# A change to a kernel

A Trainium2 kernel in Tile for eight cores. Each change is traced through the code before it is run; then its result is given, and at the end why.

## The inputs

From the reference program:

~~~python
kernel_name = 'mk_sandwich_d1_jaxref_r4_da796e'
~~~

The reference program's inputs, by name, type and shape, before any split over the cores:

~~~text
L0_attn_x: bfloat16 [8, 512, 512]
L0_attn_w_attn: bfloat16 [512, 1536]
L0_attn_b_attn: bfloat16 [1536]
L0_attn_w_proj: bfloat16 [512, 512]
L0_attn_b_proj: bfloat16 [512]
L0_ffn_w_fc: bfloat16 [2048, 512]
L0_ffn_w_proj: bfloat16 [512, 2048]
~~~

## The kernel

This version passes the check below.

~~~python
from contextlib import ExitStack
from concourse import mybir, bass
from concourse.libnrt import PhysicalAddress, get_dma_mask_from_physical, logical_to_physical_core_id
BF = mybir.dt.bfloat16
F32 = mybir.dt.float32
I32 = mybir.dt.int32
ACT = mybir.ActivationFunctionType
ALU = mybir.AluOpType
AX = mybir.AxisListType
ET = mybir.EngineType
T, E, H, HD, F = 512, 512, 16, 32, 2048
NT = T // 128
NE = E // 128
BUSY = (ET.PE, ET.Activation, ET.DVE, ET.Pool)
GROUPS = [list(range(8))]
ROOT_E = 22.625
V_SCALE = ROOT_E / E ** 0.5
def input_shard_spec():
    a = ("core_a", "core_b", "hbm")
    return {
        "L0_attn_x": (a, None, None),
        "L0_ffn_w_fc": (a, None),
        "L0_ffn_w_proj": (None, a),
    }
def kernel(tc, ins, outs):
    nc = tc.nc
    out = outs[0]
    V, S, G, PE = nc.vector, nc.scalar, nc.gpsimd, nc.tensor
    with ExitStack() as es:
        sb = es.enter_context(tc.sbuf_pool(name="sb", bufs=1))
        wk = es.enter_context(tc.sbuf_pool(name="wk", bufs=3))
        ps = es.enter_context(tc.psum_pool(name="ps", bufs=1))
        xin = ins["L0_attn_x"][0].rearrange("(i p) e -> p i e", p=128)
        wa = ins["L0_attn_w_attn"].rearrange("(c p) (w e) -> p c w e", p=128, w=3)
        x = [sb.tile([128, E], BF, name=f"x{i}") for i in range(NT)]
        wqk = [sb.tile([128, NE, 2, 256], BF, name=f"wqk{k}") for k in range(2)]
        wfc = sb.tile([128, 2, E], BF, name="wfc")
        wpj = sb.tile([128, NE, 256], BF, name="wpj")
        wv = sb.tile([128, NE, E], BF, name="wv")
        wo = sb.tile([128, NE, E], BF, name="wo")
        nc.sync.dma_start(out=x[0][:], in_=xin[:, 0, :])
        nc.scalar.dma_start(out=x[1][:], in_=xin[:, 1, :])
        nc.sync.dma_start(out=wqk[0][:, :, 0, :], in_=wa[:, :, 0, 0:256])
        nc.scalar.dma_start(out=wqk[0][:, :, 1, :], in_=wa[:, :, 1, 0:256])
        nc.sync.dma_start(out=wfc[:], in_=ins["L0_ffn_w_fc"].rearrange("(q p) d -> p q d", p=128))
        nc.sync.dma_start(out=wpj[:], in_=ins["L0_ffn_w_proj"].rearrange("(c p) h -> p c h", p=128))
        nc.sync.dma_start(out=wv[:], in_=wa[:, :, 2, :])
        nc.sync.dma_start(out=x[2][:], in_=xin[:, 2, :])
        nc.sync.dma_start(out=x[3][:], in_=xin[:, 3, :])
        nc.sync.dma_start(out=wqk[1][:, :, 0, :], in_=wa[:, :, 0, 256:512])
        nc.sync.dma_start(out=wqk[1][:, :, 1, :], in_=wa[:, :, 1, 256:512])
        nc.sync.dma_start(out=wo[:], in_=ins["L0_attn_w_proj"].rearrange("(c p) e -> p c e", p=128))
        ba = ins["L0_attn_b_attn"]
        bv = sb.tile([128, E], BF, name="bv")
        bqk_r = sb.tile([8, 128], BF, name="bqk_r")
        bo = sb.tile([1, E], BF, name="bo")
        es.enter_context(tc.manual_schedule(engines={ET.PE, ET.Activation, ET.DVE, ET.Pool}))
        wsrc = sb.tile([128, 512], BF, name="wsrc")
        V.memset(wsrc[:], 0.0)
        ident = sb.tile([128, 128], BF, name="ident")
        G.memset(ident[:], 0.0)
        G.affine_select(ident[:], ident[:], [[-1, 128]], ALU.not_equal, 1.0, base=0, channel_multiplier=1)
        nhalf = sb.tile([128, 8], F32, name="nhalf")
        G.memset(nhalf[:], -0.5)
        G.dma_start(out=bqk_r[:], in_=ba[0:1024].rearrange("(g p) -> g p", p=128))
        ones_f = sb.tile([128, 128], F32, name="ones_f")
        ones_b = sb.tile([128, 128], BF, name="ones_b")
        vaug = sb.tile([128, NT, H, HD + 1], BF, name="vaug")
        hT = [sb.tile([128, 16, 128], BF, name=f"hT{j}") for j in range(NT)]
        warm = ps.tile([128, 512], F32, name="warm", tag="mm", bufs=2)
        for _ in range(10):
            PE.matmul(warm[:], lhsT=wsrc[:, 0:128], rhs=wsrc[:], start=True, stop=True)
        def rsqrt(dst, src):
            G.tensor_tensor(dst, src, nhalf[:, 0:src.shape[-1]], ALU.pow)
        def transpose4(src4):
            t = ps.tile([128, 4, 128], BF, name="tp", tag="av", bufs=2)
            for c in range(4):
                PE.transpose(t[:, c, :], src4(c), ident[:])
            return t
        xnT = sb.tile([128, NE, T], BF, name="xnT")
        mv = sb.tile([128, NT, 2], F32, name="mv1")
        ve = sb.tile([128, NT], F32, name="ve1")
        r1 = [sb.tile([128, 1], F32, name=f"r1_{k}") for k in range(NT)]
        sums = sb.tile([128, 2], F32, name="sums")
        junk = sb.tile([128, 1024], BF, name="junk")
        xn = {}
        def ln_stats(i):
            st = wk.tile([128, 6], F32, name="st")
            V.bn_stats(st[:], x[i][:])
            V.bn_aggr(mv[:, i, :], st[:])
            V.tensor_scalar(ve[:, i:i + 1], mv[:, i, 1:2], 1e-5, None, ALU.add)
            rsqrt(r1[i][:], ve[:, i:i + 1])
        def ln_stats_act(i):
            S.activation(junk[:, 0:E], x[i][:], ACT.Copy, accum_out=sums[:, 0:1])
            S.activation(junk[:, 0:E], x[i][:], ACT.Square, accum_out=sums[:, 1:2])
        def ln_stats_act2(i):
            V.tensor_scalar(mv[:, i, 0:1], sums[:, 0:1], 1.0 / E, None, ALU.mult)
            m2 = wk.tile([128, 1], F32, name="m2")
            V.scalar_tensor_tensor(m2[:], mv[:, i, 0:1], 1.0, mv[:, i, 0:1], ALU.mult, ALU.mult)
            V.tensor_scalar(mv[:, i, 1:2], sums[:, 1:2], 1.0 / E, 1e-5, ALU.mult, ALU.add)
            V.tensor_tensor(ve[:, i:i + 1], mv[:, i, 1:2], m2[:], ALU.subtract)
            rsqrt(r1[i][:], ve[:, i:i + 1])
        def ln_apply(i):
            xn[i] = wk.tile([128, E], BF, name="xn", bufs=4)
            V.tensor_scalar(xn[i][:], x[i][:], mv[:, i, 0:1], r1[i][:], ALU.subtract, ALU.mult)
        def x_T(i, copy):
            t = transpose4(lambda c: xn[i][:, c * 128:(c + 1) * 128])
            copy(xnT[:, :, i * 128:(i + 1) * 128], t[:])
        def v_proj(i):
            p = ps.tile([128, E], F32, name="mm", tag="mm", bufs=2)
            for c in range(NE):
                PE.matmul(p[:], lhsT=xnT[:, c, i * 128:(i + 1) * 128], rhs=wv[:, c, :], start=c == 0, stop=c == NE - 1)
            V.scalar_tensor_tensor(vaug[:, i, :, 0:HD], p[:].rearrange("p (h d) -> p h d", d=HD), V_SCALE,
                                   bv[:].rearrange("p (h d) -> p h d", d=HD), ALU.mult, ALU.add)
        asum = sb.tile([128, 2], F32, name="asum")
        every_s = sb.tile([128, 8, 2], F32, name="every_s")
        bqk = sb.tile([128, 4, 2], F32, name="bqk")
        w1r = sb.tile([128, NE, 256], BF, name="w1r")
        w2r = sb.tile([128, 2, E], BF, name="w2r")
        ln_stats_act(1)
        ln_stats(0)
        ln_stats_act2(1)
        ln_apply(0)
        ln_apply(1)
        G.dma_start(out=bv[:], in_=ba[1024:1536].partition_broadcast(128))
        G.dma_start(out=bo[:], in_=ins["L0_attn_b_proj"][:].rearrange("(o e) -> o e", o=1))
        G.memset(vaug[:, :, :, HD:HD + 1], ROOT_E)
        G.memset(ones_f[:], 1.0)
        G.memset(ones_b[:], 1.0)
        x_T(0, S.copy)
        x_T(1, S.copy)
        tb = ps.tile([128, 8], BF, name="tb", tag="mm", bufs=2)
        PE.transpose(tb[:], bqk_r[:], ident[0:8, 0:8])
        V.tensor_copy(bqk[:], tb[:].rearrange("p (w g) -> p g w", w=2))
        S.activation(junk[:], wfc[:].rearrange("p c o -> p (c o)"), ACT.Abs, accum_out=asum[:, 0:1])
        S.activation(junk[:], wpj[:].rearrange("p c o -> p (c o)"), ACT.Abs, accum_out=asum[:, 1:2])
        with tc.collective(replica_groups=GROUPS, shared_outs=[every_s[:]], sems=1) as cc:
            cc.remote_dma_broadcast_einops(every_s[:], asum[:], remote_sem=cc.sems[0], repeat="R p f -> S p R f")
            cc.wait_inc(cc.sems[0], 16, acquire=[every_s[:]])
        qk = [sb.tile([128, 4, 2, 256], BF, name=f"qk{k}") for k in range(2)]
        O = [sb.tile([128, 2, E], BF, name=f"O{j}") for j in range(2)]
        ri_all = sb.tile([128, 16, 2, 2], F32, name="ri_all")
        def qk_proj(half, g):
            p = ps.tile([128, 2, 256], F32, name="mm", tag="mm", bufs=2)
            for which in range(2):
                w = wqk[g // 2][:, :, which, (g % 2) * 128:(g % 2 + 1) * 128]
                for c in range(NE):
                    PE.matmul(p[:, which, :], lhsT=w[:, c, :], rhs=xnT[:, c, half * 256:half * 256 + 256], start=c == 0, stop=c == NE - 1)
            V.tensor_tensor(qk[half][:, g], p[:], bqk[:, g, :].unsqueeze(2).to_broadcast([128, 2, 256]), ALU.add)
        class Unit:
            def __init__(self, g, pr, half):
                self.g, self.pr, self.half = g, pr, half
                self.q0 = half * 256
                tiles = [(i, max(self.q0, i * 128)) for i in range(2 * half + 2)]
                self.chunks = [tiles] if half == 0 else [tiles[0:2], tiles[2:4]]
                self.pt = {}
            def scores(self, n):
                g, pr, q0 = self.g, self.pr, self.q0
                ch = self.chunks[n]
                sc = ps.tile([128, 2, 512], F32, name="sc", tag="sc", bufs=2)
                p = wk.tile([128, 2, 512], BF, name="pt", bufs=6)
                off = 0
                for i, t0 in ch:
                    w = q0 + 256 - t0
                    for hh in range(2):
                        a = 32 * (2 * pr + hh)
                        PE.matmul(sc[:, hh, off:off + w], lhsT=qk[i // 2][a:a + 32, g, 1, (i % 2) * 128:(i % 2 + 1) * 128],
                                  rhs=qk[self.half][a:a + 32, g, 0, t0 - q0:256], start=True, stop=True, tile_position=(a, 0))
                    self.pt[i] = (p, off, t0)
                    off += w
                S.activation(p[:, :, 0:off], sc[:, :, 0:off], ACT.Exp)
                for i, t0 in ch:
                    if i * 128 >= q0:
                        o = self.pt[i][1]
                        G.affine_select(p[:, :, o:o + 128], p[:, :, o:o + 128], [[0, 2], [1, 128]], ALU.is_ge, 0.0, base=0, channel_multiplier=-1)
            def values(self):
                g, pr, half = self.g, self.pr, self.half
                bank = ps.tile([128, 512], F32, name="av", tag="av", bufs=2)
                av = bank[:, 0:4 * HD + 4].rearrange("p (j h d) -> p j h d", j=2, h=2)
                for _ in range(2):
                    PE.matmul(bank[:, 256:512], lhsT=wsrc[:, 0:128], rhs=wsrc[:, 0:256], start=True, stop=True)
                for jj in range(2):
                    j = 2 * half + jj
                    for hh in range(2):
                        for i in range(j + 1):
                            p, o, t0 = self.pt[i]
                            o += j * 128 - t0
                            PE.matmul(av[:, jj, hh, :], lhsT=p[:, hh, o:o + 128], rhs=vaug[:, i, 4 * g + 2 * pr + hh, :], start=i == 0, stop=i == j)
                ri = ri_all[:, half * 8 + 2 * g + pr]
                V.reciprocal(ri, av[:, :, :, HD])
                c0 = 128 * g + 64 * pr
                V.tensor_tensor(O[half][:, :, c0:c0 + 64].rearrange("p j (h d) -> p j h d", d=HD), av[:, :, :, 0:HD],
                                ri.unsqueeze(3).to_broadcast([128, 2, 2, HD]), ALU.mult)
        cnt = sb.tile([128, 1], F32, name="cnt")
        flag = sb.tile([1, 1], I32, name="flag")
        def count_safe():
            lo = wk.tile([128, 64], F32, name="lo", bufs=1)
            f = ri_all[:].rearrange("p u j h -> p (u j h)")
            V.tensor_scalar(lo[:], f, 2.0 ** -60, None, ALU.is_gt)
            V.scalar_tensor_tensor(lo[:], f, 2.0 ** 60, lo[:], ALU.is_lt, ALU.mult, accum_out=cnt[:])
        def set_flag():
            n = ps.tile([1, 1], F32, name="n", tag="av", bufs=2)
            PE.matmul(n[:], lhsT=cnt[:], rhs=ones_f[:, 0:1], start=True, stop=True)
            V.tensor_scalar(flag[:], n[:], 64.0 * 128 + 0.5, None, ALU.is_lt)
        def attention_true_max():
            for h in range(H):
                g, a = h // 4, 32 * (h % 4)
                for j in range(NT):
                    w = (j + 1) * 128
                    sc = ps.tile([128, 2, 512], F32, name="sc", tag="sc", bufs=2)
                    for i in range(j + 1):
                        PE.matmul(sc[:, 0, i * 128:(i + 1) * 128], lhsT=qk[j // 2][a:a + 32, g, 0, (j % 2) * 128:(j % 2 + 1) * 128],
                                  rhs=qk[i // 2][a:a + 32, g, 1, (i % 2) * 128:(i % 2 + 1) * 128], start=True, stop=True, tile_position=(a, 0))
                    s = wk.tile([128, E], F32, name="zz", bufs=2)
                    V.tensor_copy(s[:, 0:w], sc[:, 0, 0:w])
                    G.affine_select(s[:, w - 128:w], s[:, w - 128:w], [[-1, 128]], ALU.is_ge, -3e38, base=0, channel_multiplier=1)
                    nm = wk.tile([128, 1], F32, name="nmu")
                    V.tensor_reduce(nm[:], s[:, 0:w], axis=AX.X, op=ALU.max)
                    V.tensor_scalar(nm[:], nm[:], -1.0, None, ALU.mult)
                    p = wk.tile([128, 2, 512], BF, name="pt", bufs=6)
                    S.activation(p[:, 0, 0:w], s[:, 0:w], ACT.Exp, bias=nm[:])
                    t = ps.tile([128, 4, 128], BF, name="tp", tag="av", bufs=2)
                    for i in range(j + 1):
                        PE.transpose(t[:, i, :], p[:, 0, i * 128:(i + 1) * 128], ident[:])
                    V.tensor_copy(p[:, 1, 0:w], t[:].rearrange("p i t -> p (i t)")[:, 0:w])
                    av = ps.tile([128, HD + 1], F32, name="av1", tag="av", bufs=2)
                    for i in range(j + 1):
                        PE.matmul(av[:], lhsT=p[:, 1, i * 128:(i + 1) * 128], rhs=vaug[:, i, h, :], start=i == 0, stop=i == j)
                    ri = wk.tile([128, 1], F32, name="mu2")
                    V.reciprocal(ri[:], av[:, HD:HD + 1])
                    V.tensor_scalar(O[j // 2][:, j % 2, h * HD:(h + 1) * HD], av[:, 0:HD], ri[:], None, ALU.mult)
        gam = sb.tile([128, 2], F32, name="gam")
        thr = sb.tile([128, 2], F32, name="thr")
        nthr = sb.tile([128, 2], F32, name="nthr")
        w1m = sb.tile([128, 1024], BF, name="w1m")
        w2m = sb.tile([128, 1024], BF, name="w2m")
        csm = sb.tile([128, 4], F32, name="csm")
        w1T = sb.tile([128, 8, 1024], BF, name="w1T")
        w2T = sb.tile([128, 8, 1024], BF, name="w2T")
        cs8 = sb.tile([128, 8, 4], F32, name="cs8")
        csb = sb.tile([128, E], F32, name="csb")
        def w_transposes(n):
            if n < 2:
                t = transpose4(lambda c: wfc[:, n, c * 128:(c + 1) * 128])
                V.tensor_copy(w1r[:, :, n * 128:(n + 1) * 128], t[:])
            else:
                q = n - 2
                t = transpose4(lambda c: wpj[:, c, q * 128:(q + 1) * 128])
                V.tensor_copy(w2r[:, q, :].rearrange("p (c o) -> p c o", o=128), t[:])
        def gammas():
            tot = sb.tile([128, 2], F32, name="tot")
            V.tensor_reduce(tot[:], every_s[:].rearrange("p r f -> p f r"), axis=AX.X, op=ALU.add)
            pg = ps.tile([128, 2], F32, name="pg", tag="av", bufs=2)
            PE.matmul(pg[:], lhsT=ones_f[:], rhs=tot[:], start=True, stop=True)
            V.tensor_scalar(gam[:], pg[:], 1.0 / (F * E), None, ALU.mult)
            V.tensor_scalar(thr[:], gam[:], 1e-6, 0.5, ALU.add, ALU.mult)
            V.tensor_scalar(nthr[:], thr[:], -1.0, None, ALU.mult)
        def ternary(k, src, dst):
            f = src[:].rearrange("p c o -> p (c o)")
            lt = wk.tile([128, 1024], BF, name="lt", bufs=1)
            V.tensor_scalar(lt[:], f, nthr[:, k:k + 1], None, ALU.is_lt)
            V.scalar_tensor_tensor(dst[:], f, thr[:, k:k + 1], lt[:], ALU.is_gt, ALU.subtract)
        def my_colsum():
            pc = ps.tile([128, 4], F32, name="pc", tag="av", bufs=2)
            for c in range(4):
                for q in range(2):
                    PE.matmul(pc[:, c:c + 1], lhsT=w2m[:, q * 512 + c * 128:q * 512 + c * 128 + 128], rhs=ones_b[:, 0:1], start=q == 0, stop=q == 1)
            V.tensor_copy(csm[:], pc[:])
        def colsum():
            cs = sb.tile([128, 4], F32, name="cs")
            V.tensor_reduce(cs[:], cs8[:].rearrange("p r c -> p c r"), axis=AX.X, op=ALU.add)
            dg = sb.tile([128, 4, 128], F32, name="dg")
            pcs = ps.tile([128, E], F32, name="pcs", tag="mm", bufs=2)
            for c in range(4):
                V.tensor_scalar(dg[:, c, :], ident[:], cs[:, c:c + 1], None, ALU.mult)
                PE.matmul(pcs[:, c * 128:(c + 1) * 128], lhsT=ones_f[:], rhs=dg[:, c, :], start=True, stop=True)
            V.tensor_copy(csb[:], pcs[:])
        x1 = [sb.tile([128, E], F32, name=f"x1_{j}") for j in range(NT)]
        mr = [sb.tile([128, 1], F32, name=f"mr{j}") for j in range(NT)]
        x2 = [sb.tile([128, E], BF, name=f"x2_{j}") for j in range(NT)]
        x2T = [sb.tile([128, NE, 128], BF, name=f"x2T{j}") for j in range(NT)]
        def stats(src):
            st = wk.tile([128, 6], F32, name="st")
            V.bn_stats(st[:], src)
            m = wk.tile([128, 2], F32, name="m")
            V.bn_aggr(m[:], st[:])
            return m
        def bridge(j, tag="mm"):
            t = transpose4(lambda c: O[j // 2][:, j % 2, c * 128:(c + 1) * 128])
            oT = wk.tile([128, NE, 128], BF, name="oT")
            V.tensor_copy(oT[:], t[:])
            yield
            p = ps.tile([128, E], F32, name="mm", tag=tag, bufs=2)
            for c in range(NE):
                PE.matmul(p[:], lhsT=oT[:, c, :], rhs=wo[:, c, :], start=c == 0, stop=False)
            PE.matmul(p[:], lhsT=ones_b[0:1, :], rhs=bo[:], start=False, stop=True)
            m = stats(p[:])
            v = wk.tile([128, 1], F32, name="v")
            V.tensor_scalar(v[:], m[:, 1:2], 1e-5, None, ALU.add)
            r = wk.tile([128, 1], F32, name="r")
            rsqrt(r[:], v[:])
            yield
            V.scalar_tensor_tensor(x1[j][:], p[:], r[:], x[j][:], ALU.mult, ALU.add)
            V.tensor_tensor(mr[j][:], m[:, 0:1], r[:], ALU.mult)
            m = stats(x1[j][:])
            v = wk.tile([128, 1], F32, name="v")
            V.tensor_scalar(v[:], m[:, 1:2], 1.0 + 1e-6, 1e-11, ALU.mult, ALU.add)
            r = wk.tile([128, 1], F32, name="r")
            rsqrt(r[:], v[:])
            yield
            V.tensor_scalar(x2[j][:], x1[j][:], m[:, 0:1], r[:], ALU.subtract, ALU.mult)
            yield
            t = transpose4(lambda c: x2[j][:, c * 128:(c + 1) * 128])
            V.tensor_copy(x2T[j][:], t[:])
            yield
        w1v = w1T[:].rearrange("p r (c q o) -> p r c q o", c=NE, q=2)
        w2v = w2T[:].rearrange("p r (q o) -> p r q o", q=2)
        res = [sb.tile([128, E], BF, name=f"res{j}") for j in range(NT)]
        h2 = {}
        def ffn1(j, half):
            if half == 0 and j not in h2:
                h2[j] = wk.tile([128, 16, 128], BF, name="h2", bufs=2)
            sc = ps.tile([128, 2, 512], F32, name="sc", tag="sc", bufs=2)
            for kk in range(8):
                k = half * 8 + kk
                for c in range(NE):
                    PE.matmul(sc[:, kk // 4, (kk % 4) * 128:(kk % 4 + 1) * 128], lhsT=w1v[:, k // 2, c, k % 2, :], rhs=x2T[j][:, c, :],
                              start=c == 0, stop=c == NE - 1)
            S.activation(hT[j][:, half * 8:half * 8 + 8, :], sc[:].rearrange("p b (k t) -> p (b k) t", t=128), ACT.Gelu, scale=gam[:, 0:1])
        def squares(j):
            for half in range(2):
                h = hT[j][:, half * 8:half * 8 + 8, :]
                V.tensor_tensor(h2[j][:, half * 8:half * 8 + 8, :], h, h, ALU.mult)
        acc = {}
        def sums(j):
            gr = ps.tile([128, 2], F32, name="gr", tag="av", bufs=2)
            for n, src in ((0, hT[j]), (1, h2[j])):
                for k in range(16):
                    PE.matmul(gr[:, n:n + 1], lhsT=src[:, k, :], rhs=ones_b[:, 0:1], start=k == 0, stop=k == 15)
            acc[j, 0] = gr
        def product(j):
            if (j, 1) not in acc:
                acc[j, 1] = ps.tile([128, E], F32, name="mm", tag="mm", bufs=2)
            for k in range(16):
                PE.matmul(acc[j, 1][:], lhsT=hT[j][:, k, :], rhs=w2v[:, k // 2, k % 2, :], start=k == 0, stop=k == 15)
        def finish(j):
            gr, p = acc[j, 0], acc[j, 1]
            nmu = wk.tile([128, 1], F32, name="nmu")
            V.tensor_scalar(nmu[:], gr[:, 0:1], -1.0 / F, None, ALU.mult)
            mu2 = wk.tile([128, 1], F32, name="mu2")
            V.tensor_scalar(mu2[:], nmu[:], nmu[:], -1e-6, ALU.mult, ALU.add)
            v = wk.tile([128, 1], F32, name="v")
            V.scalar_tensor_tensor(v[:], gr[:, 1:2], 1.0 / F, mu2[:], ALU.mult, ALU.subtract)
            r = wk.tile([128, 1], F32, name="r")
            rsqrt(r[:], v[:])
            z = wk.tile([128, E], F32, name="z", bufs=2)
            V.scalar_tensor_tensor(z[:], csb[:], nmu[:], p[:], ALU.mult, ALU.add)
            m = stats(z[:])
            cj = wk.tile([128, 1], F32, name="cj")
            V.tensor_scalar(cj[:], r[:], gam[:, 1:2], None, ALU.mult)
            c2 = wk.tile([128, 1], F32, name="c2")
            V.tensor_tensor(c2[:], cj[:], cj[:], ALU.mult)
            v2 = wk.tile([128, 1], F32, name="v2")
            V.tensor_scalar(v2[:], m[:, 1:2], c2[:], 1e-5, ALU.mult, ALU.add)
            r2 = wk.tile([128, 1], F32, name="r2")
            rsqrt(r2[:], v2[:])
            g = wk.tile([128, 1], F32, name="g")
            V.tensor_tensor(g[:], r2[:], cj[:], ALU.mult)
            nk = wk.tile([128, 1], F32, name="nk")
            V.scalar_tensor_tensor(nk[:], m[:, 0:1], g[:], mr[j][:], ALU.mult, ALU.add)
            zz = wk.tile([128, E], F32, name="zz", bufs=2)
            V.tensor_scalar(zz[:], z[:], g[:], nk[:], ALU.mult, ALU.subtract)
            V.tensor_tensor(res[j][:], zz[:], x1[j][:], ALU.add)
        units = {(g, pr, h): Unit(g, pr, h) for g in range(4) for pr in range(2) for h in range(2)}
        A = lambda g, pr: units[g, pr, 0]
        B = lambda g, pr: units[g, pr, 1]
        br = [bridge(j) for j in range(NT)]
        step = lambda j: next(br[j])
        qk_proj(0, 0)
        qk_proj(0, 1)
        A(0, 0).scores(0)
        A(0, 1).scores(0)
        ln_stats(2)
        ln_stats(3)
        V.tensor_scalar(bv[:], bv[:], V_SCALE, None, ALU.mult)
        v_proj(0)
        A(1, 0).scores(0)
        v_proj(1)
        A(1, 1).scores(0)
        A(0, 0).values()
        qk_proj(0, 2)
        A(0, 1).values()
        w_transposes(0)
        w_transposes(1)
        qk_proj(0, 3)
        A(2, 0).scores(0)
        A(1, 0).values()
        A(2, 1).scores(0)
        w_transposes(2)
        w_transposes(3)
        ln_apply(2)
        ln_apply(3)
        A(1, 1).values()
        A(3, 0).scores(0)
        x_T(2, S.copy)
        gammas()
        x_T(3, S.copy)
        A(3, 1).scores(0)
        A(2, 0).values()
        ternary(0, w1r, w1m)
        qk_proj(1, 0)
        A(2, 1).values()
        v_proj(2)
        B(0, 0).scores(0)
        A(3, 0).values()
        with tc.collective(replica_groups=GROUPS, shared_outs=[w1T[:], w2T[:], cs8[:]], sems=3) as cc:
            cc.remote_dma_broadcast_einops(w1T[:], w1m[:], remote_sem=cc.sems[0], repeat="R p f -> S p R f")
            ternary(1, w2r, w2m)
            B(0, 0).scores(1)
            A(3, 1).values()
            v_proj(3)
            B(0, 1).scores(0)
            step(0)
            qk_proj(1, 1)
            B(0, 1).scores(1)
            my_colsum()
            cc.remote_dma_broadcast_einops(w2T[:], w2m[:], remote_sem=cc.sems[1], repeat="R p f -> S p R f")
            cc.remote_dma_broadcast_einops(cs8[:], csm[:], remote_sem=cc.sems[2], repeat="R p f -> S p R f")
            cc.wait_inc(cc.sems[0], 16, acquire=[w1T[:]])
            cc.wait_inc(cc.sems[1], 16, acquire=[w2T[:]])
            cc.wait_inc(cc.sems[2], 16, acquire=[cs8[:]])
        B(0, 0).values()
        step(0)
        B(1, 0).scores(0)
        step(1)
        B(1, 0).scores(1)
        B(0, 1).values()
        qk_proj(1, 2)
        B(1, 1).scores(0)
        step(0)
        B(1, 1).scores(1)
        step(1)
        B(1, 0).values()
        step(0)
        B(2, 0).scores(0)
        qk_proj(1, 3)
        B(2, 0).scores(1)
        B(1, 1).values()
        step(1)
        B(2, 1).scores(0)
        step(0)
        B(2, 1).scores(1)
        B(2, 0).values()
        step(1)
        B(3, 0).scores(0)
        B(3, 0).scores(1)
        B(2, 1).values()
        step(1)
        B(3, 1).scores(0)
        B(3, 1).scores(1)
        B(3, 0).values()
        ffn1(0, 0)
        B(3, 1).values()
        count_safe()
        step(2)
        step(3)
        ffn1(0, 1)
        step(2)
        step(3)
        ffn1(1, 0)
        set_flag()
        step(2)
        step(3)
        ffn1(1, 1)
        step(2)
        step(3)
        product(0)
        unsafe = nc.values_load(flag[0:1, 0:1], min_val=0, max_val=1, engines=BUSY)
        with tc.If(unsafe != 0, preferred_fallthrough_block=True):
            attention_true_max()
            for j in range(NT):
                for _ in bridge(j, "sc"):
                    pass
            for j in range(2):
                ffn1(j, 0)
                ffn1(j, 1)
            product(0)
        step(2)
        step(3)
        squares(0)
        sums(0)
        squares(1)
        colsum()
        every = [sb.tile([128, 8, E], BF, name=f"every{j}") for j in range(NT)]
        ov = out.rearrange("b (j p) e -> p b j e", p=128)
        with tc.collective(replica_groups=GROUPS, shared_outs=[e[:] for e in every], sems=NT) as cc:
            def send(j):
                for arm in tc.SwitchCoreId([ET.Pool, ET.SP]):
                    rank = arm.logical % 8
                    chip = arm.logical - rank
                    phys = [logical_to_physical_core_id(chip + k, arm.node_id_4, trn_type="TRN2") for k in range(8)]
                    masks = [get_dma_mask_from_physical(phys[k], phys[0]) for k in range(8)]
                    if rank:
                        pa = PhysicalAddress.from_phys(phys[0], node_id=arm.node_id_4)
                        cc.remote_dma(every[j][:, rank, :], res[j][:], remote_sem=cc.sems[j], pid=pa.pnc, routing_id=pa.rid, dma_engine_mask=masks[rank])
                    else:
                        if j == 0:
                            cc.wait_entry_barrier(synchronizes=[every[k][:] for k in range(NT)])
                        nc.sync.dma_start(out=ov[:, 0, j, :], in_=res[j][:])
                        cc.wait_inc(cc.sems[j], sum(bin(m).count("1") for m in masks[1:]), acquire=[every[j][:]])
                        nc.sync.dma_start(out=ov[:, 1:8, j, :], in_=every[j][:, 1:8, :])
            finish(0)
            send(0)
            ffn1(2, 0)
            ffn1(2, 1)
            product(1)
            sums(1)
            squares(2)
            finish(1)
            send(1)
            ffn1(3, 0)
            ffn1(3, 1)
            product(2)
            sums(2)
            squares(3)
            finish(2)
            send(2)
            sums(3)
            product(3)
            finish(3)
            send(3)
~~~

## The check

Each version is built for the chip and then run in the instruction-level simulator with its race detector on. The run must end, and the outputs must be finite and agree with the reference within bounds. A version can fail by a data race, a semaphore race, a deadlock, NaN or inf, wrong values, a read of memory that it has not written, or a refusal by the build. The simulator fills memory that was never written with NaN and refuses most reads of bytes that still belong to an earlier tile. Tile gives a tile its slot at its first write; tiles of one tag take their slots in the order in which the code first writes them, while other ready work may be reordered; a deadlock over slots is found when the kernel is built.

## Change 1, to the kernel above

~~~diff
--- before.py
+++ after.py
@@ -270,7 +270,7 @@
             cs = sb.tile([128, 4], F32, name="cs")
             V.tensor_reduce(cs[:], cs8[:].rearrange("p r c -> p c r"), axis=AX.X, op=ALU.add)
             dg = sb.tile([128, 4, 128], F32, name="dg")
-            pcs = ps.tile([128, E], F32, name="pcs", tag="mm", bufs=2)
+            pcs = ps.tile([128, E], F32, name="pcs", tag="av", bufs=2)
             for c in range(4):
                 V.tensor_scalar(dg[:, c, :], ident[:], cs[:, c:c + 1], None, ALU.mult)
                 PE.matmul(pcs[:, c * 128:(c + 1) * 128], lhsT=ones_f[:], rhs=dg[:, c, :], start=True, stop=True)
@@ -278,6 +278,7 @@
         x1 = [sb.tile([128, E], F32, name=f"x1_{j}") for j in range(NT)]
         mr = [sb.tile([128, 1], F32, name=f"mr{j}") for j in range(NT)]
         x2 = [sb.tile([128, E], BF, name=f"x2_{j}") for j in range(NT)]
+        oT = [sb.tile([128, NE, 128], BF, name=f"oT{j}") for j in range(NT)]
         x2T = [sb.tile([128, NE, 128], BF, name=f"x2T{j}") for j in range(NT)]
         def stats(src):
             st = wk.tile([128, 6], F32, name="st")
@@ -287,12 +288,11 @@
             return m
         def bridge(j, tag="mm"):
             t = transpose4(lambda c: O[j // 2][:, j % 2, c * 128:(c + 1) * 128])
-            oT = wk.tile([128, NE, 128], BF, name="oT")
-            V.tensor_copy(oT[:], t[:])
+            V.tensor_copy(oT[j][:], t[:])
             yield
             p = ps.tile([128, E], F32, name="mm", tag=tag, bufs=2)
             for c in range(NE):
-                PE.matmul(p[:], lhsT=oT[:, c, :], rhs=wo[:, c, :], start=c == 0, stop=False)
+                PE.matmul(p[:], lhsT=oT[j][:, c, :], rhs=wo[:, c, :], start=c == 0, stop=False)
             PE.matmul(p[:], lhsT=ones_b[0:1, :], rhs=bo[:], start=False, stop=True)
             m = stats(p[:])
             v = wk.tile([128, 1], F32, name="v")
@@ -374,7 +374,7 @@
         units = {(g, pr, h): Unit(g, pr, h) for g in range(4) for pr in range(2) for h in range(2)}
         A = lambda g, pr: units[g, pr, 0]
         B = lambda g, pr: units[g, pr, 1]
-        br = [bridge(j) for j in range(NT)]
+        br = [bridge(j, "mm" if j < 2 else "sc") for j in range(NT)]
         step = lambda j: next(br[j])
         qk_proj(0, 0)
         qk_proj(0, 1)
@@ -465,32 +465,35 @@
         step(2)
         step(3)
         ffn1(0, 1)
-        step(2)
-        step(3)
+        set_flag()
         ffn1(1, 0)
-        set_flag()
-        step(2)
-        step(3)
+        unsafe = nc.values_load(flag[0:1, 0:1], min_val=0, max_val=1, engines=BUSY)
+        squares(0)
         ffn1(1, 1)
-        step(2)
-        step(3)
         product(0)
-        unsafe = nc.values_load(flag[0:1, 0:1], min_val=0, max_val=1, engines=BUSY)
         with tc.If(unsafe != 0, preferred_fallthrough_block=True):
             attention_true_max()
             for j in range(NT):
                 for _ in bridge(j, "sc"):
-                    pass
+                    if j > 1:
+                        break
             for j in range(2):
                 ffn1(j, 0)
                 ffn1(j, 1)
+            squares(0)
             product(0)
         step(2)
         step(3)
-        squares(0)
+        squares(1)
+        product(1)
+        step(2)
+        step(3)
         sums(0)
-        squares(1)
         colsum()
+        step(2)
+        step(3)
+        step(2)
+        step(3)
         every = [sb.tile([128, 8, E], BF, name=f"every{j}") for j in range(NT)]
         ov = out.rearrange("b (j p) e -> p b j e", p=128)
         with tc.collective(replica_groups=GROUPS, shared_outs=[e[:] for e in every], sems=NT) as cc:
@@ -511,15 +514,14 @@
                         nc.sync.dma_start(out=ov[:, 1:8, j, :], in_=every[j][:, 1:8, :])
             finish(0)
             send(0)
+            sums(1)
             ffn1(2, 0)
             ffn1(2, 1)
-            product(1)
-            sums(1)
-            squares(2)
             finish(1)
             send(1)
             ffn1(3, 0)
             ffn1(3, 1)
+            squares(2)
             product(2)
             sums(2)
             squares(3)
~~~

### Trace

1. Hunks in order.
 - `colsum`: `pcs` moves from tag "mm" to tag "av" (one bank, bufs=2).
 - New `oT = [sb.tile([128, NE, 128], BF, ...)]`, four persistent tiles.
 - `bridge`: the local `wk` tile `oT` goes; the copy and four matmuls use `oT[j]`.
 - `br`: bridges 2 and 3 put `p` in tag "sc" instead of "mm".
 - Main order: `set_flag()` and `values_load` move earlier. `squares(0)` goes before `ffn1(1, 1)` and again inside the `If`. Steps two to four of bridges 2 and 3 go after the `If`. `product(1)` and `squares(1)` are placed among them, and `sums(0)`, `colsum()` come before steps four and five.
 - In the `If`, bridges 2 and 3 break at their first yield.
 - Tail: `sums(1)` moves before `ffn1(2, 0)`, and `squares(2)` to after `ffn1(3, 1)`.

2. Names. `bridge` no longer assigns `oT`, so `oT[j]` resolves to the list in the enclosing function, created before any bridge runs. `V.tensor_copy(oT[j][:], t[:])` writes all 4x128 columns, from PSUM to SBUF in bf16, before `oT[j][:, c, :]` is read as the stationary operand. Each read therefore has its writer.

3. SBUF space, in bytes per partition.
 - `sb` before the change: through `vaug` 33184; `hT` 16384 gives 49568; `xnT`, small statistics and `junk` give 55936; `asum`, `every_s`, `bqk`, `w1r`, `w2r` give 60160; `qk`, `O`, `ri_all` give 72704; flags, thresholds, `w1m`, `w2m`, `csm` give 76992; `w1T`, `w2T` give 109760; `cs8`, `csb`, `tot`, `cs`, `dg` give 114048; `x1`, `mr`, `x2`, `x2T`, `res` give 134656; `every` 32768 gives 167424. The new `oT` adds 4096, making 171520.
 - `wk` without `oT`: 13 small tags x 3 x 32 = 1248, `xn` 4096, `pt` 12288, `lo` 256, `z` and `zz` 8192, `h2` 8192, `lt` 2048, making 36320.
 - The sum is 207840. The Trainium skill's page "SBUF — State Buffer" gives about 208 KiB usable. It fits with about 5,000 bytes over, and the net growth is only 1024.

4. PSUM totals: "mm" 2 banks, "av" 2, "sc" 2 x 2 = 4, which is 8. `pcs` is 512 fp32, exactly one bank, so the "av" slot size stays one bank. `p` in "sc" uses the first bank of a two-bank slot. No total changes.

5. Do the bridge steps still come out at five each? Bridge 2: step one after `count_safe()`; two directly after the `If`; three after `product(1)`; four after `colsum()`; five in the last pair. The generator has five yields, so no call runs past the end. `x2T[2]` is written by step five and read by `ffn1(2, 0)`, later.

6. Does the unsafe branch leave bridges 2 and 3 right? `if j > 1: break` stops after `oT[j]` is copied from the recomputed `O`. The suspended `br[2]` then resumes after the `If` with `p`, reading the same `oT[2]`. Everything else of bridges 2 and 3 (`x1`, `mr`, `x2`, `x2T`) is computed after the `If`. A broken generator has not yet written a `p`, so it leaves no slot held. On both branches the resumed step reads the right bytes.

7. `h2[0]` in the `If`. `ffn1(0, 0)` calls `tile()` and `squares(0)` first writes it before the `If`, after both halves of `hT[0]` exist (`ffn1(0, 0)`, `ffn1(0, 1)`). Inside, `ffn1(0, ...)` rewrites `hT[0]`, `squares(0)` refreshes `h2[0]`, and `product(0)` reuses the tile in `acc[0, 1]`. No tile used after the branch gets its first write inside it. `squares(1)` and `product(1)` follow the branch, so they see the final `hT[1]`.

8. `values_load` moved. `flag` is written by `set_flag()` just before `ffn1(1, 0)`, and `cnt` by `count_safe()` after the last `values()`. The load comes after both, and nothing rewrites `flag`.

9. Tag "sc". After the `If`, `p` of bridge 2 takes one slot and `p` of bridge 3 the other; `ffn1(1, 1)` has released its slot through Gelu. Between steps two and three stand only `squares(1)` and `product(1)`, neither of which needs "sc". Step three reads `p` for the last time, before `ffn1(2, 0)` needs a slot. Nothing waits backwards.

10. Tag "mm". `acc[0, 1]` holds one slot from `product(0)` to `finish(0)`; `product(1)` takes the other until `finish(1)`. With `pcs` still in "mm" there would be three live; now it is in "av". `product(2)` comes after `finish(0)` and `finish(1)`; `product(3)` takes the other slot. Two tiles at most are live.

11. Tag "av": can this stall? The order is `gr` of `sums(0)`, `pcs`, `t` of bridge 2, `t` of bridge 3, then `gr` of `sums(1)`. `gr` 0 stays live until `finish(0)`, which is after both transposes. `pcs` is freed by `V.tensor_copy(csb[:], pcs[:])`, ahead of step five on the vector queue. If slots were handed out strictly in turn, `t` of bridge 2 would wait for `gr` 0, whose reader follows the copy of `t`: a cycle. Tile, however, allocates a slot from a free pool at the first write, and `pcs`'s slot is free by then. Bridge 2's `t` takes it, its copy frees it, and bridge 3's `t` follows. `gr` 1 comes after `finish(0)` and finds a slot. On that allocation there is no cycle.

12. Small `wk` tags with three buffers. Steps two leave `m` for bridges 2 and 3 live, two slots. Step three of bridge 2 reads its old `m` for `mr`, and its new `m` takes the third; bridge 3's new one takes the slot bridge 2 freed. `r` behaves the same. `finish(0)` comes after step four has released them.

13. Tag "h2". `h2[2]` is first written at the moved `squares(2)`, after `sums(0)` and `sums(1)` have read both earlier tiles. `h2[3]` is written after `sums(2)`. Calling `tile()` for `h2[3]` in `ffn1(3, 0)` before that takes no slot.

14. Tail data. `finish(0)` reads `csb`, `gr` 0, `acc[0, 1]`, all written. `finish(1)` comes after `sums(1)` and the early `product(1)`. `product(2)` and `sums(2)` follow `squares(2)`. `send` and its semaphores are untouched.

15. PSUM collisions and accumulation. "PSUM — Partial Sum Buffer" says two engines on one bank and quadrant at once collide. Every moved pair is a Tile-tracked access to one tile, which Tile serialises by bank, and live tiles hold different banks. `pcs`'s four column groups are each a single `start=True` matmul, so no open group loses its bits. In `gr`, column 0 finishes before column 1 starts.

16. Weighing. No fault followed from the lines. The riskiest new access is the first write of bridge 2's `t` in "av" while `gr` 0 is held; it is closed by `V.tensor_copy(csb[:], pcs[:])`, which frees the second slot. A residual risk lies in the slot hand-out. The forecast is that this version passes.

Verdict before the run: it passes the check (chance of passing: 83 in 100).

### Result

The version passed the check.

## Why change 1 passed

A near version deadlocked:

~~~text
concourse.bass_interp.DeadlockException: Deadlock detected!
Tile pcs_3057 (needed by I-3059, InstMatmult from kernel.py::276) is waiting for a slot of tag 'mm' of pool 'ps' (bufs=2); all of that tag's slots are held by mm_1128, mm_2984.
If the tiles on a line above must be live at the same time, raise bufs= for their tag or give some of them another tag.
Core 0, ins I-3061, InstMatmult from kernel.py::276 deadlocked waiting for instruction I-3059, InstMatmult from kernel.py::276 to start in instruction I-3061
Core 0, ins I-3063, InstMatmult from kernel.py::276 deadlocked waiting for instruction I-3061, InstMatmult from kernel.py::276 to start in instruction I-3063
[cut]
~~~

From that version to this one:

~~~diff
--- before.py
+++ after.py
@@ -271,5 +271,5 @@
             V.tensor_reduce(cs[:], cs8[:].rearrange("p r c -> p c r"), axis=AX.X, op=ALU.add)
             dg = sb.tile([128, 4, 128], F32, name="dg")
-            pcs = ps.tile([128, E], F32, name="pcs", tag="mm", bufs=2)
+            pcs = ps.tile([128, E], F32, name="pcs", tag="av", bufs=2)
             for c in range(4):
                 V.tensor_scalar(dg[:, c, :], ident[:], cs[:, c:c + 1], None, ALU.mult)
@@ -493,5 +493,4 @@
         step(2)
         step(3)
-        sums(1)
         step(2)
         step(3)
@@ -516,4 +515,5 @@
             finish(0)
             send(0)
+            sums(1)
             ffn1(2, 0)
             ffn1(2, 1)
~~~

Rule, from the code and the near run's message: a PSUM slot is freed only after its tile's last access, so a tile whose value that access needs cannot wait for the slot.

Two products are now live at once: `product(0)` and the earlier `product(1)` hold both "mm" slots until `finish(0)` and `finish(1)`. `finish(0)` reads `csb`, which `V.tensor_copy(csb[:], pcs[:])` fills from `pcs`. With `pcs` in "mm", its matmul waits for a slot that only `finish` can free, while `finish` waits for `csb`. That is the near version's message: `pcs_3057` waits for tag 'mm', held by `mm_1128` and `mm_2984`, likely those two products. The line that prevents this is `pcs = ps.tile([128, E], F32, name="pcs", tag="av", bufs=2)`.

"av" then has its own limit of two. The `gr` of `sums(0)` keeps one slot until `finish(0)`. The other serves `pcs` and then the step-five transposes of bridges 2 and 3, each freed by its own copy. Putting `sums(1)` after `finish(0)` keeps the second `gr` out of that period. With `sums(1)` left ahead of the last two steps, both `gr` tiles would hold "av" while the transposes wait (not run).

On a chip. No chip run of this version is shown, and a pass in the simulator leaves that open.

The trace in hindsight. Steps 10 and 11 decide it. Step 10 says that with `pcs` in "mm" "there would be three live", which is what the near run reports; step 11 follows the free "av" slot through `pcs` and both transposes. The SBUF total recounts to 171520 + 36320 = 207840 bytes, about 5,000 under the roughly 208 KiB usable. The pass settles step 11's doubt over strict turns: the build accepted this order of "av" tiles. It also settles the resumed bridges of steps 5 and 6 on the path that was run; whether the unsafe branch ran is not shown.

To carry over. When a change makes an accumulator live earlier, list for each PSUM tag the tiles held until their last readers, and check that, where those tiles hold all of that tag's slots, no tile which those readers depend on needs another slot of the same tag.
